# DLRM tower with folded CIN weights: regrouping the batches that transpose the folded weight slices through PSUM into w12

A Trainium2 kernel in raw Bass, reviewed for correctness before it was run.

## The reference

~~~python
import numpy as np
import jax
import jax.numpy as jnp
def _softmax(x, axis=-1):
    return jax.nn.softmax(x, axis=axis)
def _gelu(x):
    return jax.nn.gelu(x, approximate=True)
def _silu(x):
    return jax.nn.silu(x)
def _sigmoid(x):
    return jax.nn.sigmoid(x)
def _layernorm(x, axis=-1, eps=1e-05):
    m = jnp.mean(x, axis=axis, keepdims=True)
    v = jnp.var(x, axis=axis, keepdims=True)
    return (x - m) / jnp.sqrt(v + eps)
def _scatter_add(tgt, idx, src, axis=0):
    return tgt.at[idx].add(src)
def _segment_sum(src, seg, n):
    return jax.ops.segment_sum(src, seg, n)
kernel_name = 'mk_dlrm_tower_d1_rec_r8_32f0d0'
def setup_inputs(seed: int=0):
    np.random.seed(seed)
    _w = jnp.asarray
    def _rec_inputs():
        import jax
        import jax.numpy as jnp
        _tk = jax.random.key(seed)
        dense_ctx = jax.random.normal(jax.random.fold_in(_tk, 190), (512, 16), jnp.float32)
        ids = jnp.stack([jax.random.randint(jax.random.fold_in(_tk, 200 + f), (512,), 0, v, jnp.int32) for f, v in enumerate([1250, 1250, 1000, 1000, 1000, 12500, 12500, 1250, 12500, 1000, 1000, 125000, 125000, 1250, 12500, 12500, 12500, 1000, 125000, 125000, 125000, 12500, 12500, 1000, 125000, 12500])], axis=1)
        tbl_0 = 0.05 * jax.random.normal(jax.random.fold_in(_tk, 500 + 0), (1250, 32), jnp.float32)
        tbl_1 = 0.05 * jax.random.normal(jax.random.fold_in(_tk, 500 + 1), (1250, 32), jnp.float32)
        tbl_2 = 0.05 * jax.random.normal(jax.random.fold_in(_tk, 500 + 2), (1000, 32), jnp.float32)
        tbl_3 = 0.05 * jax.random.normal(jax.random.fold_in(_tk, 500 + 3), (1000, 32), jnp.float32)
        tbl_4 = 0.05 * jax.random.normal(jax.random.fold_in(_tk, 500 + 4), (1000, 32), jnp.float32)
        tbl_5 = 0.05 * jax.random.normal(jax.random.fold_in(_tk, 500 + 5), (12500, 32), jnp.float32)
        tbl_6 = 0.05 * jax.random.normal(jax.random.fold_in(_tk, 500 + 6), (12500, 32), jnp.float32)
        tbl_7 = 0.05 * jax.random.normal(jax.random.fold_in(_tk, 500 + 7), (1250, 32), jnp.float32)
        tbl_8 = 0.05 * jax.random.normal(jax.random.fold_in(_tk, 500 + 8), (12500, 32), jnp.float32)
        tbl_9 = 0.05 * jax.random.normal(jax.random.fold_in(_tk, 500 + 9), (1000, 32), jnp.float32)
        tbl_10 = 0.05 * jax.random.normal(jax.random.fold_in(_tk, 500 + 10), (1000, 32), jnp.float32)
        tbl_11 = 0.05 * jax.random.normal(jax.random.fold_in(_tk, 500 + 11), (125000, 32), jnp.float32)
        tbl_12 = 0.05 * jax.random.normal(jax.random.fold_in(_tk, 500 + 12), (125000, 32), jnp.float32)
        tbl_13 = 0.05 * jax.random.normal(jax.random.fold_in(_tk, 500 + 13), (1250, 32), jnp.float32)
        tbl_14 = 0.05 * jax.random.normal(jax.random.fold_in(_tk, 500 + 14), (12500, 32), jnp.float32)
        tbl_15 = 0.05 * jax.random.normal(jax.random.fold_in(_tk, 500 + 15), (12500, 32), jnp.float32)
        tbl_16 = 0.05 * jax.random.normal(jax.random.fold_in(_tk, 500 + 16), (12500, 32), jnp.float32)
        tbl_17 = 0.05 * jax.random.normal(jax.random.fold_in(_tk, 500 + 17), (1000, 32), jnp.float32)
        tbl_18 = 0.05 * jax.random.normal(jax.random.fold_in(_tk, 500 + 18), (125000, 32), jnp.float32)
        tbl_19 = 0.05 * jax.random.normal(jax.random.fold_in(_tk, 500 + 19), (125000, 32), jnp.float32)
        tbl_20 = 0.05 * jax.random.normal(jax.random.fold_in(_tk, 500 + 20), (125000, 32), jnp.float32)
        tbl_21 = 0.05 * jax.random.normal(jax.random.fold_in(_tk, 500 + 21), (12500, 32), jnp.float32)
        tbl_22 = 0.05 * jax.random.normal(jax.random.fold_in(_tk, 500 + 22), (12500, 32), jnp.float32)
        tbl_23 = 0.05 * jax.random.normal(jax.random.fold_in(_tk, 500 + 23), (1000, 32), jnp.float32)
        tbl_24 = 0.05 * jax.random.normal(jax.random.fold_in(_tk, 500 + 24), (125000, 32), jnp.float32)
        tbl_25 = 0.05 * jax.random.normal(jax.random.fold_in(_tk, 500 + 25), (12500, 32), jnp.float32)
        _rk = jax.random.fold_in(_tk, 7)
        W_top1 = 0.0606339 * jax.random.normal(jax.random.fold_in(_tk, 801), (272, 512), jnp.float32)
        W_top2 = 0.0441942 * jax.random.normal(jax.random.fold_in(_tk, 802), (512, 256), jnp.float32)
        W_top3 = 0.0625 * jax.random.normal(jax.random.fold_in(_tk, 803), (256, 1), jnp.float32)
        b_top1 = jnp.zeros((512,), jnp.float32)
        b_top2 = jnp.zeros((256,), jnp.float32)
        return (dense_ctx, ids, tbl_0, tbl_1, tbl_2, tbl_3, tbl_4, tbl_5, tbl_6, tbl_7, tbl_8, tbl_9, tbl_10, tbl_11, tbl_12, tbl_13, tbl_14, tbl_15, tbl_16, tbl_17, tbl_18, tbl_19, tbl_20, tbl_21, tbl_22, tbl_23, tbl_24, tbl_25, W_top1, b_top1, W_top2, b_top2, W_top3)
    dense_ctx, ids, tbl_0, tbl_1, tbl_2, tbl_3, tbl_4, tbl_5, tbl_6, tbl_7, tbl_8, tbl_9, tbl_10, tbl_11, tbl_12, tbl_13, tbl_14, tbl_15, tbl_16, tbl_17, tbl_18, tbl_19, tbl_20, tbl_21, tbl_22, tbl_23, tbl_24, tbl_25, W_top1, b_top1, W_top2, b_top2, W_top3 = _rec_inputs()
    def _L0_rec_setup():
        import jax, jax.numpy as jnp
        import numpy as np
        M_FIELDS = 26
        H1 = 128
        H2 = 128
        BATCH = 256
        EMB_K = 32
        def _cin_layer(x_prev, x0, W, b):
            return jnp.einsum('bik,bjk,hij->bhk', x_prev, x0, W) + b[None, :, None]
        key = jax.random.key(seed)
        k0, k1, k2, k3, k4 = jax.random.split(key, 5)
        inputs = jax.random.normal(k0, (BATCH, M_FIELDS, EMB_K), dtype=jnp.float32)
        W1 = jax.random.normal(k1, (H1, M_FIELDS, M_FIELDS), dtype=jnp.float32) * 0.05
        b1 = jax.random.normal(k2, (H1,), dtype=jnp.float32) * 0.05
        W2 = jax.random.normal(k3, (H2, H1, M_FIELDS), dtype=jnp.float32) * 0.05
        b2 = jax.random.normal(k4, (H2,), dtype=jnp.float32) * 0.05
        return {'inputs': inputs, 'W1': W1, 'b1': b1, 'W2': W2, 'b2': b2}
    _L0_rec_all = _L0_rec_setup()
    _L0_rec_in = {k: v for k, v in _L0_rec_all.items() if k in ('W1', 'b1', 'W2', 'b2')}
    del _L0_rec_all
    return {'dense_ctx': dense_ctx, 'ids': ids, 'tbl_0': tbl_0, 'tbl_1': tbl_1, 'tbl_2': tbl_2, 'tbl_3': tbl_3, 'tbl_4': tbl_4, 'tbl_5': tbl_5, 'tbl_6': tbl_6, 'tbl_7': tbl_7, 'tbl_8': tbl_8, 'tbl_9': tbl_9, 'tbl_10': tbl_10, 'tbl_11': tbl_11, 'tbl_12': tbl_12, 'tbl_13': tbl_13, 'tbl_14': tbl_14, 'tbl_15': tbl_15, 'tbl_16': tbl_16, 'tbl_17': tbl_17, 'tbl_18': tbl_18, 'tbl_19': tbl_19, 'tbl_20': tbl_20, 'tbl_21': tbl_21, 'tbl_22': tbl_22, 'tbl_23': tbl_23, 'tbl_24': tbl_24, 'tbl_25': tbl_25, 'W_top1': W_top1, 'b_top1': b_top1, 'W_top2': W_top2, 'b_top2': b_top2, 'W_top3': W_top3, 'L0_rec_W1': _L0_rec_in['W1'], 'L0_rec_b1': _L0_rec_in['b1'], 'L0_rec_W2': _L0_rec_in['W2'], 'L0_rec_b2': _L0_rec_in['b2']}
def reference(dense_ctx, ids, tbl_0, tbl_1, tbl_2, tbl_3, tbl_4, tbl_5, tbl_6, tbl_7, tbl_8, tbl_9, tbl_10, tbl_11, tbl_12, tbl_13, tbl_14, tbl_15, tbl_16, tbl_17, tbl_18, tbl_19, tbl_20, tbl_21, tbl_22, tbl_23, tbl_24, tbl_25, W_top1, b_top1, W_top2, b_top2, W_top3, L0_rec_W1, L0_rec_b1, L0_rec_W2, L0_rec_b2):
    import jax
    import jax.numpy as jnp
    def _L0_rec_ref(inputs, W1, b1, W2, b2):
        import jax, jax.numpy as jnp
        import numpy as np
        M_FIELDS = 26
        H1 = 128
        H2 = 128
        BATCH = 256
        EMB_K = 32
        def _cin_layer(x_prev, x0, W, b):
            return jnp.einsum('bik,bjk,hij->bhk', x_prev, x0, W) + b[None, :, None]
        x1 = _cin_layer(inputs, inputs, W1, b1)
        x2 = _cin_layer(x1, inputs, W2, b2)
        res = jnp.concatenate([x1, x2], axis=1)
        return jnp.sum(res, axis=-1)
    e = jnp.stack([tbl_0[ids[:, 0]], tbl_1[ids[:, 1]], tbl_2[ids[:, 2]], tbl_3[ids[:, 3]], tbl_4[ids[:, 4]], tbl_5[ids[:, 5]], tbl_6[ids[:, 6]], tbl_7[ids[:, 7]], tbl_8[ids[:, 8]], tbl_9[ids[:, 9]], tbl_10[ids[:, 10]], tbl_11[ids[:, 11]], tbl_12[ids[:, 12]], tbl_13[ids[:, 13]], tbl_14[ids[:, 14]], tbl_15[ids[:, 15]], tbl_16[ids[:, 16]], tbl_17[ids[:, 17]], tbl_18[ids[:, 18]], tbl_19[ids[:, 19]], tbl_20[ids[:, 20]], tbl_21[ids[:, 21]], tbl_22[ids[:, 22]], tbl_23[ids[:, 23]], tbl_24[ids[:, 24]], tbl_25[ids[:, 25]]], axis=1)
    z = _L0_rec_ref(e, L0_rec_W1, L0_rec_b1, L0_rec_W2, L0_rec_b2)
    z = z.reshape(z.shape[0], -1)
    h = jnp.concatenate([z, dense_ctx], axis=1)
    h = jnp.maximum(h @ W_top1 + b_top1, 0.0)
    h = jnp.maximum(h @ W_top2 + b_top2, 0.0)
    y = h @ W_top3
    return y
_drawn_inputs = setup_inputs
def setup_inputs(seed=0):
    import zlib
    import numpy as np
    out = dict(_drawn_inputs(seed))
    spreads = {'b_top1': (0.0, 0.8), 'b_top2': (0.0, 0.8)}
    factors = {'tbl_0': 8.0,
     'tbl_1': 8.0,
     'tbl_2': 8.0,
     'tbl_3': 8.0,
     'tbl_4': 8.0,
     'tbl_5': 8.0,
     'tbl_6': 8.0,
     'tbl_7': 8.0,
     'tbl_8': 8.0,
     'tbl_9': 8.0,
     'tbl_10': 8.0,
     'tbl_11': 8.0,
     'tbl_12': 8.0,
     'tbl_13': 8.0,
     'tbl_14': 8.0,
     'tbl_15': 8.0,
     'tbl_16': 8.0,
     'tbl_17': 8.0,
     'tbl_18': 8.0,
     'tbl_19': 8.0,
     'tbl_20': 8.0,
     'tbl_21': 7.526,
     'tbl_22': 8.0,
     'tbl_23': 8.0,
     'tbl_24': 8.0,
     'tbl_25': 8.0,
     'L0_rec_W1': 8.0,
     'L0_rec_W2': 3.983,
     'dense_ctx': 6.003}
    for name, (base, spread) in spreads.items():
        noise = np.random.default_rng([zlib.crc32(name.encode()), seed]).standard_normal(out[name].shape)
        drawn = base * np.exp(spread * noise) if base else spread * noise
        out[name] = jnp.asarray(drawn.astype(out[name].dtype))
    for name, factor in factors.items():
        out[name] = (out[name] * factor).astype(out[name].dtype)
    return out
~~~

## The kernel before

This version read memory that it had not written, or went out of bounds:

~~~text
RuntimeError: Attempt to read data for psum tensor h1_ps (id: 6) accessed memory that's partially uninitialized
~~~

~~~python
from contextlib import ExitStack
import concourse.bass as bass
from concourse import mybir
F32 = mybir.dt.float32
I32 = mybir.dt.int32
ALU = mybir.AluOpType
ACT = mybir.ActivationFunctionType
P = 128
QUARTERS = 4
ROWS = P // QUARTERS
def tri(j):
    return j * (j + 1) // 2
def chunks_of_pairs(fields):
    cuts, j0, room = [], 0, P - 1
    for j in range(fields + 1):
        if j == fields or tri(j + 1) - tri(j0) > room:
            cuts.append((j0, j))
            j0, room = j, P
    return cuts
def dlrm_tower(nc, dense, ids, tables, W_top1, b_top1, W_top2, b_top2, W_top3, W1, b1, W2, b2, out):
    BATCH, ND = dense.shape
    NF = ids.shape[1]
    K = tables[0].shape[1]
    H = W1.shape[0]
    H1, H2 = W_top2.shape
    BLOCKS = BATCH // P
    assert H == P and K == P // QUARTERS and BATCH % P == 0 and H1 % P == 0 and H2 % P == 0
    M1, M2 = H1 // P, H2 // P
    HALF = NF // 2
    CH = chunks_of_pairs(NF)
    assert len(CH) == 3
    NCH = len(CH)
    PAIRS = [tri(b) - tri(a) + (c == 0) for c, (a, b) in enumerate(CH)]
    CONST = PAIRS[0] - 1
    LS = [NF + 1 - a for a, _ in CH]
    LOFF = [sum(LS[:c]) for c in range(NCH)]
    WIDE = [n * QUARTERS for n in LS]
    PER = [4, 8, 8]
    assert all(n * w <= 512 for n, w in zip(PER, WIDE))
    GROUPS = [ROWS // n for n in PER]
    GOFF = [sum(GROUPS[:c]) for c in range(NCH)]
    NG = sum(GROUPS)
    RING = 4
    PARTS = [0, NF // 3, 2 * NF // 3, NF]
    CUTS = [0, HALF, NF - 3, NF]
    LOW = HALF * HALF
    FW = LOW + (NF - HALF) * NF + 1
    def pos(a, b):
        return a * HALF + b if a < HALF else LOW + (a - HALF) * NF + b
    with ExitStack() as ctx:
        def sb(name, shape, dt=F32):
            return ctx.enter_context(nc.sbuf_tensor(name, shape, dt))
        def bank(name):
            return ctx.enter_context(nc.psum_tensor(name, [P, 512], F32))
        def sem(name):
            return ctx.enter_context(nc.semaphore(name))
        idx = sb("idx", [P, BLOCKS, NF], I32)
        idx_now = sb("idx_now", [P, NF], I32)
        emb = sb("emb", [P, NF, K])
        embT = sb("embT", [P, ROWS, NF])
        diag = sb("diag", [P, ROWS, NF + 1, QUARTERS])
        pairs = [sb(f"pairs{c}", [P, ROWS, PAIRS[c]]) for c in range(NCH)]
        T = sb("T", [P, sum(LS), P])
        w1_nat = sb("w1_nat", [P, NF, NF])
        w1f = sb("w1f", [P, FW])
        F = sb("F", [P, NF, FW])
        room_a = sb("room_a", [P, sum(LS) * P])
        w2_nat = room_a[:, 0:H * NF].rearrange("p (i l) -> p i l", l=NF)
        w12 = room_a[:, :].rearrange("p (l h) -> p l h", h=P)
        TRI = sum(PAIRS[c] * LS[c] for c in range(NCH))
        room_b = sb("room_b", [P, max(TRI, NF * H)])
        w2t = room_b[:, 0:NF * H].rearrange("p (l h) -> p l h", h=H)
        toff = [sum(PAIRS[d] * LS[d] for d in range(c)) for c in range(NCH)]
        w12t = [room_b[:, toff[c]:toff[c] + PAIRS[c] * LS[c]].rearrange("p (l n) -> p l n", n=PAIRS[c])
                for c in range(NCH)]
        top1 = sb("top1", [P, 2, H1])
        top1d = sb("top1d", [ND + 1, H1])
        top2 = sb("top2", [P, M1, H2])
        top3 = sb("top3", [P, M2])
        b2_sb = sb("b2_sb", [P, 1])
        kb2 = sb("kb2", [P, 1])
        bt2 = sb("bt2", [P, M2])
        dense_nat = sb("dense_nat", [P, BLOCKS, ND + 1])
        denseT = sb("denseT", [ND + 1, BLOCKS, P])
        ident = sb("ident", [P, P])
        z = sb("z", [P, 2, P])
        h1 = sb("h1", [P, M1, P])
        h2 = sb("h2", [P, M2, P])
        y = sb("y", [1, P])
        ring = [bank(f"ring{n}") for n in range(RING)]
        z_ps = bank("z_ps")
        h1_ps = bank("h1_ps")
        h2_ps = bank("h2_ps")
        turn_ps = bank("turn_ps")
        y_ps = h2_ps[0:1, M2 * P:(M2 + 1) * P]
        s_ids = sem("s_ids")
        s_w1 = sem("s_w1")
        s_w2 = sem("s_w2")
        s_dense = sem("s_dense")
        s_top = sem("s_top")
        s_ident0 = sem("s_ident0")
        s_ident = sem("s_ident")
        s_idx = sem("s_idx")
        s_emb = [sem(f"s_emb{f}") for f in range(NF)]
        s_room = sem("s_room")
        s_set = sem("s_set")
        s_w1f0 = sem("s_w1f0")
        s_w1f = sem("s_w1f")
        s_turned = sem("s_turned")
        s_pairs = sem("s_pairs")
        s_fold = sem("s_fold")
        s_w12t = sem("s_w12t")
        s_kb2 = sem("s_kb2")
        s_diag = sem("s_diag")
        s_dT_ps = sem("s_dT_ps")
        s_dT = sem("s_dT")
        s_w2t_ps = sem("s_w2t_ps")
        s_w2t = sem("s_w2t")
        s_F_ps = sem("s_F_ps")
        s_F = sem("s_F")
        s_w12_ps = sem("s_w12_ps")
        s_w12 = sem("s_w12")
        s_T_ps = sem("s_T_ps")
        s_T = sem("s_T")
        s_z_ps = sem("s_z_ps")
        s_z = sem("s_z")
        s_h1_ps = sem("s_h1_ps")
        s_h1 = sem("s_h1")
        s_h2_ps = sem("s_h2_ps")
        s_h2 = sem("s_h2")
        s_y_ps = sem("s_y_ps")
        s_y = sem("s_y")
        s_out = sem("s_out")
        SLICES = [(c, n) for c in range(NCH) for n in range(LS[c])]
        W12_BATCHES = [SLICES[n:n + 4] for n in range(0, len(SLICES), 4)]
        W2_BATCHES = [range(n, min(n + 4, NF)) for n in range(0, NF, 4)]
        NTOP = 7
        block = ctx.enter_context(nc.Block())
        @block.sync
        def _(sp):
            sp.dma_start(idx[:, :, :], ids.rearrange("(q p) f -> p q f", p=P)).then_inc(s_ids, 16)
            sp.dma_start(w1_nat[:, :, :], W1).then_inc(s_w1, 16)
            sp.dma_start(w1f[:, FW - 1:FW], b1.rearrange("(p o) -> p o", o=1)).then_inc(s_w1, 16)
            sp.dma_start(room_a[0:P // 2, 0:H * NF], W2.rearrange("h i l -> h (i l)")[0:P // 2, :]).then_inc(s_w2, 16)
            sp.dma_start(dense_nat[:, :, 0:ND], dense.rearrange("(q p) d -> p q d", p=P)).then_inc(s_dense, 16)
            sp.dma_start(top1[:, :, :], W_top1[0:2 * P, :].rearrange("(c p) n -> p c n", p=P)).then_inc(s_top, 16)
            sp.dma_start(top1d[0:ND, :], W_top1[2 * P:2 * P + ND, :]).then_inc(s_top, 16)
            sp.dma_start(top1d[ND:ND + 1, :], b_top1.rearrange("(o n) -> o n", o=1)).then_inc(s_top, 16)
            sp.dma_start(top2[:, :, :], W_top2.rearrange("(c p) n -> p c n", p=P)).then_inc(s_top, 16)
            sp.dma_start(b2_sb[:, :], b2.rearrange("(p o) -> p o", o=1)).then_inc(s_top, 16)
            with nc.allow_non_contiguous_dma(reason="a few hundred words"):
                sp.dma_start(bt2[:, :], b_top2.rearrange("(c p) -> p c", p=P)).then_inc(s_top, 16)
                sp.dma_start(top3[:, :], W_top3.rearrange("(c p) o -> p (c o)", p=P)).then_inc(s_top, 16)
            with nc.sync.Fori(0, BLOCKS) as b:
                sp.wait_ge(s_y, b + 1)
                sp.dma_start(out[bass.ds(b * P, P), :].rearrange("p o -> o p"), y[:, :]).then_inc(s_out, 16)
            sp.wait_ge(s_out, 16 * BLOCKS)
        @block.gpsimd
        def _(pool):
            nc.gpsimd.memset(ident[:, :], 0.0).then_inc(s_ident0, 1)
            pool.wait_ge(s_ident0, 1)
            nc.gpsimd.affine_select(out=ident[:, :], in_=ident[:, :], compare_op=ALU.not_equal, fill=1.0, base=0,
                                    pattern=[[-1, P]], channel_multiplier=1).then_inc(s_ident, 1)
            pool.wait_ge(s_ids, 16)
            def gathers(b, later):
                for part in range(len(PARTS) - 1):
                    f0, f1 = PARTS[part], PARTS[part + 1]
                    if later:
                        pool.wait_ge(s_turned, b * NF - NF + f1)
                        pool.sem_inc(s_room, 1)
                    ids_now = (idx[:, bass.ds(b, 1), f0:f1].rearrange("p o f -> p (o f)") if later
                               else idx[:, b, f0:f1])
                    nc.gpsimd.tensor_copy(idx_now[:, f0:f1], ids_now).then_inc(s_idx, 1)
                    pool.wait_ge(s_idx, b * (len(PARTS) - 1) + part + 1)
                    if later:
                        pool.sem_inc(s_room, 1)
                    for f in range(f0, f1):
                        nc.gpsimd.indirect_dma_start(emb[:, f, :], None, tables[f],
                                                     bass.IndirectOffsetOnAxis(ap=idx_now[:, f:f + 1], axis=0)
                                                     ).then_inc(s_emb[f], 16)
            gathers(0, False)
            with nc.gpsimd.Fori(1, BLOCKS) as b:
                gathers(b, True)
        @block.scalar
        def _(act):
            act.dma_start(room_a[P // 2:P, 0:H * NF], W2.rearrange("h i l -> h (i l)")[P // 2:P, :]).then_inc(s_w2, 16)
            act.wait_ge(s_dT_ps, 1)
            nc.scalar.copy(denseT[:, :, :].rearrange("p b (r q) -> p b q r", q=QUARTERS),
                           h1_ps[0:ND + 1, :].rearrange("p (b q r) -> p b q r", b=BLOCKS, q=QUARTERS)).then_inc(s_dT, 1)
            for n, batch in enumerate(W2_BATCHES):
                act.wait_ge(s_w2t_ps, n + 1)
                nc.scalar.copy(w2t[:, batch[0]:batch[-1] + 1, :],
                               ring[n % 2][:, 0:len(batch) * P].rearrange("p (l h) -> p l h", h=P)).then_inc(s_w2t, 1)
            for c in range(NF):
                act.wait_ge(s_F_ps, c + 1)
                nc.scalar.copy(F[:, c, :], ring[2 + c % 2][:, 0:FW]).then_inc(s_F, 1)
            act.wait_ge(s_top, 16 * NTOP)
            nc.scalar.mul(kb2[:, :], b2_sb[:, :], float(K)).then_inc(s_kb2, 1)
            def spread(b):
                for part in range(len(CUTS) - 1):
                    f0, f1 = CUTS[part], CUTS[part + 1]
                    act.wait_ge(s_turned, NF * b + f1)
                    for q in range(QUARTERS):
                        quarter = slice(q * ROWS, (q + 1) * ROWS)
                        last = nc.scalar.copy(diag[quarter, :, f0:f1, q], embT[quarter, :, f0:f1])
                    last.then_inc(s_diag, 1)
            def keep_T(b, c):
                for g in range(GROUPS[c]):
                    n = GOFF[c] + g
                    act.wait_ge(s_T_ps, NG * b + n + 1)
                    src = ring[n % RING][0:PAIRS[c], 0:PER[c] * WIDE[c]].rearrange(
                        "p (r l q) -> p l r q", r=PER[c], q=QUARTERS)
                    dst = T[0:PAIRS[c], LOFF[c]:LOFF[c] + LS[c],
                            g * PER[c] * QUARTERS:(g + 1) * PER[c] * QUARTERS].rearrange(
                        "p l (r q) -> p l r q", q=QUARTERS)
                    nc.scalar.copy(dst, src).then_inc(s_T, 1)
            def keep_z(b):
                act.wait_ge(s_z_ps, b + 1)
                nc.scalar.copy(z[:, 0, :], z_ps[:, 0:P])
                nc.scalar.activation(z[:, 1, :], z_ps[:, P:2 * P], ACT.Identity, bias=kb2[:, 0:1]).then_inc(s_z, 1)
            def relu1(b):
                act.wait_ge(s_h1_ps, b + 1)
                nc.scalar.activation(h1[:, :, :], h1_ps[:, 0:M1 * P].rearrange("p (m n) -> p m n", n=P),
                                     ACT.Relu).then_inc(s_h1, 1)
            def relu2(b):
                act.wait_ge(s_h2_ps, b + 1)
                for m in range(M2):
                    last = nc.scalar.activation(h2[:, m, :], h2_ps[:, m * P:(m + 1) * P], ACT.Relu, bias=bt2[:, m:m + 1])
                last.then_inc(s_h2, 1)
            def keep_y(b, later=True):
                act.wait_ge(s_y_ps, b + 1)
                if later:
                    act.wait_ge(s_out, 16 * b)
                nc.scalar.copy(y[:, :].rearrange("p (q r) -> p r q", q=QUARTERS),
                               y_ps.rearrange("p (r q) -> p r q", q=QUARTERS)).then_inc(s_y, 1)
            act.wait_ge(s_set, 1)
            spread(0)
            for c in range(NCH):
                keep_T(0, c)
            for n, batch in enumerate(W12_BATCHES):
                act.wait_ge(s_w12_ps, n + 1)
                nc.scalar.copy(w12[:, 4 * n:4 * n + len(batch), :],
                               (turn_ps if n % 2 else h1_ps)[:, 0:len(batch) * P].rearrange(
                                   "p (l h) -> p l h", h=P)).then_inc(s_w12, 1)
            act.wait_ge(s_kb2, 1)
            keep_z(0)
            spread(1)
            keep_T(1, 0)
            relu1(0)
            keep_T(1, 1)
            relu2(0)
            keep_T(1, 2)
            keep_y(0, False)
            with nc.scalar.Fori(1, BLOCKS - 1) as b:
                keep_z(b)
                spread(b + 1)
                keep_T(b + 1, 0)
                relu1(b)
                keep_T(b + 1, 1)
                relu2(b)
                keep_T(b + 1, 2)
                keep_y(b)
            keep_z(BLOCKS - 1)
            relu1(BLOCKS - 1)
            relu2(BLOCKS - 1)
            keep_y(BLOCKS - 1)
        @block.vector
        def _(dve):
            nc.vector.memset(diag[:, :, :, :], 0.0)
            nc.vector.memset(dense_nat[:, :, ND:ND + 1], 1.0)
            nc.vector.memset(pairs[0][:, :, CONST:CONST + 1], 1.0).then_inc(s_set, 1)
            dve.wait_ge(s_set, 1)
            for q in range(QUARTERS):
                last = nc.vector.memset(diag[q * ROWS:(q + 1) * ROWS, :, NF, q], 1.0)
            last.then_inc(s_set, 1)
            dve.wait_ge(s_w1, 32)
            low = w1f[:, 0:LOW].rearrange("p (a b) -> p a b", b=HALF)
            high = w1f[:, LOW:FW - 1].rearrange("p (a b) -> p a b", b=NF)
            turned = w1_nat[:, :, :].rearrange("p a b -> p b a")
            nc.vector.tensor_tensor(low, w1_nat[:, 0:HALF, 0:HALF], turned[:, 0:HALF, 0:HALF], ALU.add)
            nc.vector.tensor_tensor(high, w1_nat[:, HALF:NF, :], turned[:, HALF:NF, :], ALU.add).then_inc(s_w1f0, 1)
            flat = w1_nat[:, :, :].rearrange("p a b -> p (a b)")
            dve.wait_ge(s_w1f0, 1)
            nc.vector.tensor_copy(w1f[:, 0:LOW:HALF + 1], flat[:, 0:HALF * (NF + 1) - NF:NF + 1])
            nc.vector.tensor_copy(w1f[:, LOW + HALF:FW - 1:NF + 1],
                                  flat[:, HALF * (NF + 1):NF * NF:NF + 1]).then_inc(s_w1f, 1)
            def turn(b, f):
                dve.wait_ge(s_emb[f], 16 * (b + 1))
                nc.vector.transpose(embT[:, :, f], emb[:, f, :]).then_inc(s_turned, 1)
            def multiply(b, j):
                c = [n for n in range(NCH) if CH[n][0] <= j < CH[n][1]][0]
                at = tri(j) - tri(CH[c][0])
                dve.wait_ge(s_turned, NF * b + j + 1)
                last = nc.vector.tensor_tensor(pairs[c][:, :, at:at + j + 1], embT[:, :, 0:j + 1],
                                               embT[:, :, j:j + 1].to_broadcast([P, ROWS, j + 1]), ALU.mult)
                if j == CH[c][1] - 1:
                    last.then_inc(s_pairs, 1)
            def products(b, later):
                for f in range(NF + 1):
                    if f < NF:
                        if later and f in CUTS:
                            dve.wait_ge(s_diag, 3 * b - 2 + CUTS.index(f))
                        turn(b, f)
                    if f > 0:
                        for c in range(NCH):
                            if later and f - 1 == CH[c][0]:
                                dve.wait_ge(s_T_ps, NG * b - NG + GOFF[c] + GROUPS[c])
                        multiply(b, f - 1)
            products(0, False)
            dve.wait_ge(s_F, NF)
            for c in range(NCH):
                for j in range(*CH[c]):
                    j0 = CH[c][0]
                    at = tri(j) - tri(j0)
                    w = w12t[c]
                    nc.vector.tensor_copy(w[:, j - j0:NF - j0, at + j:at + j + 1], F[:, j:NF, pos(j, j):pos(j, j) + 1])
                    nc.vector.tensor_copy(w[:, NF - j0, at:at + j + 1], w1f[:, pos(j, 0):pos(j, j) + 1])
                    for l0, l1 in ((j, HALF), (max(j, HALF), NF)):
                        if j > 0 and l0 < l1:
                            step = pos(l0 + 1, 0) - pos(l0, 0) if l1 - l0 > 1 else 1
                            nc.vector.tensor_tensor(
                                w[:, l0 - j0:l1 - j0, at:at + j], F[:, l0:l1, pos(j, 0):pos(j, j)],
                                F[:, 0:j, pos(l0, j):pos(l1 - 1, j) + 1:step].rearrange("p i l -> p l i"), ALU.add)
            nc.vector.tensor_copy(w12t[0][:, 0:NF, CONST:CONST + 1], F[:, :, FW - 1:FW])
            nc.vector.tensor_copy(w12t[0][:, NF, CONST:CONST + 1], w1f[:, FW - 1:FW]).then_inc(s_fold, 1)
            dve.wait_ge(s_fold, 1)
            for c in range(NCH):
                for j in range(*CH[c]):
                    j0 = CH[c][0]
                    at = tri(j) - tri(j0)
                    w = w12t[c]
                    for l0, l1 in ((j + 1, HALF), (max(j + 1, HALF), NF)):
                        if l0 < l1:
                            step = NF if l0 >= HALF else HALF
                            rows = F[:, j, pos(l0, 0):pos(l1 - 1, 0) + step].rearrange("p (l i) -> p l i", i=step)
                            part = w[:, l0 - j0:l1 - j0, at:at + j + 1]
                            last = nc.vector.tensor_tensor(part, part, rows[:, :, 0:j + 1], ALU.add)
            last.then_inc(s_w12t, 1)
            with nc.vector.Fori(1, BLOCKS) as b:
                products(b, True)
        @block.tensor
        def _(pe):
            pe.wait_ge(s_ident, 1)
            pe.wait_ge(s_dense, 16)
            pe.wait_ge(s_set, 1)
            for b in range(BLOCKS):
                last = nc.tensor.transpose(h1_ps[0:ND + 1, b * P:(b + 1) * P], dense_nat[:, b, :], ident[:, :])
            last.then_inc(s_dT_ps, 1)
            pe.wait_ge(s_w2, 32)
            for n, batch in enumerate(W2_BATCHES):
                if n >= 2:
                    pe.wait_ge(s_w2t, n - 1)
                for l in batch:
                    last = nc.tensor.transpose(ring[n % 2][:, (l - batch[0]) * P:(l - batch[0] + 1) * P],
                                               w2_nat[:, :, l], ident[:, :])
                last.then_inc(s_w2t_ps, 1)
            pe.wait_ge(s_w1f, 1)
            for c in range(NF):
                pe.wait_ge(s_w2t, c // 4 + 1)
                if c >= 2:
                    pe.wait_ge(s_F, c - 1)
                nc.tensor.matmul(ring[2 + c % 2][:, 0:FW], w2t[:, c, :], w1f[:, :],
                                 start=True, stop=True).then_inc(s_F_ps, 1)
            def sums(b, c, first=False):
                pe.wait_ge(s_pairs, NCH * b + c + 1)
                if c == 0:
                    pe.wait_ge(s_diag, (len(CUTS) - 1) * (b + 1))
                for g in range(GROUPS[c]):
                    n = GOFF[c] + g
                    if not first or n >= RING:
                        pe.wait_ge(s_T, NG * b + n - RING + 1)
                    for i in range(PER[c]):
                        r = g * PER[c] + i
                        last = nc.tensor.matmul(
                            ring[n % RING][0:PAIRS[c], i * WIDE[c]:(i + 1) * WIDE[c]], pairs[c][:, r, :],
                            diag[:, r, CH[c][0]:NF + 1, :], start=True, stop=True)
                    last.then_inc(s_T_ps, 1)
            def weigh(b):
                for c in range(NCH):
                    pe.wait_ge(s_T, NG * b + GOFF[c] + GROUPS[c])
                    n = PAIRS[c]
                    at = LOFF[c] + LS[c] - 1
                    nc.tensor.matmul(z_ps[:, 0:P], w12[0:n, at, :], T[0:n, at, :], start=(c == 0), stop=(c == NCH - 1))
                for c in range(NCH):
                    n = PAIRS[c]
                    for at in range(LOFF[c], LOFF[c] + LS[c] - 1):
                        last = nc.tensor.matmul(z_ps[:, P:2 * P], w12[0:n, at, :], T[0:n, at, :],
                                                start=(at == 0), stop=(at == sum(LS) - 2))
                last.then_inc(s_z_ps, 1)
            def layer1(b, dense_block):
                pe.wait_ge(s_z, b + 1)
                for m in range(M1):
                    o = h1_ps[:, m * P:(m + 1) * P]
                    cols = slice(m * P, (m + 1) * P)
                    nc.tensor.matmul(o, top1d[:, cols], dense_block, start=True, stop=False)
                    nc.tensor.matmul(o, top1[:, 0, cols], z[:, 0, :], start=False, stop=False)
                    last = nc.tensor.matmul(o, top1[:, 1, cols], z[:, 1, :], start=False, stop=True)
                last.then_inc(s_h1_ps, 1)
            def layer2(b):
                pe.wait_ge(s_h1, b + 1)
                for m in range(M2):
                    for c in range(M1):
                        last = nc.tensor.matmul(h2_ps[:, m * P:(m + 1) * P], top2[:, c, m * P:(m + 1) * P], h1[:, c, :],
                                                start=(c == 0), stop=(c == M1 - 1))
                last.then_inc(s_h2_ps, 1)
            def layer3(b):
                pe.wait_ge(s_h2, b + 1)
                for m in range(M2):
                    last = nc.tensor.matmul(y_ps, top3[:, m:m + 1], h2[:, m, :], start=(m == 0), stop=(m == M2 - 1))
                last.then_inc(s_y_ps, 1)
            pe.wait_ge(s_F, NF)
            pe.wait_ge(s_set, 2)
            for c in range(NCH):
                sums(0, c, True)
            pe.wait_ge(s_w12t, 1)
            pe.wait_ge(s_dT, 1)
            for n, batch in enumerate(W12_BATCHES):
                if n >= 2:
                    pe.wait_ge(s_w12, n - 1)
                for i, (c, l) in enumerate(batch):
                    last = nc.tensor.transpose((turn_ps if n % 2 else h1_ps)[0:PAIRS[c], i * P:(i + 1) * P],
                                               w12t[c][:, l, :], ident[:, :])
                last.then_inc(s_w12_ps, 1)
            pe.wait_ge(s_w12, len(W12_BATCHES))
            pe.wait_ge(s_top, 16 * NTOP)
            with nc.tensor.Fori(0, BLOCKS - 1) as b:
                weigh(b)
                sums(b + 1, 0)
                layer1(b, denseT[:, bass.ds(b, 1), :].rearrange("p o n -> p (o n)"))
                sums(b + 1, 1)
                layer2(b)
                sums(b + 1, 2)
                layer3(b)
            weigh(BLOCKS - 1)
            layer1(BLOCKS - 1, denseT[:, BLOCKS - 1, :])
            layer2(BLOCKS - 1)
            layer3(BLOCKS - 1)
def kernel(**inputs):
    import numpy as np
    import concourse.bacc as bacc
    from concourse.bass_utils import run_bass_kernel_spmd as run
    nc = bacc.Bacc("TRN2", target_bir_lowering=False, num_devices=1)
    arrays, aps = {}, {}
    for name, value in inputs.items():
        a = np.ascontiguousarray(value)
        arrays[f"in_{name}"] = a
        aps[name] = nc.dram_tensor(f"in_{name}", a.shape, mybir.dt.from_np(a.dtype), kind="ExternalInput").ap()
    batch, fields = aps["ids"].shape
    out = nc.dram_tensor("out_y", (batch, 1), F32, kind="ExternalOutput").ap()
    dlrm_tower(nc, aps["dense_ctx"], aps["ids"], [aps[f"tbl_{f}"] for f in range(fields)],
               aps["W_top1"], aps["b_top1"], aps["W_top2"], aps["b_top2"], aps["W_top3"],
               aps["L0_rec_W1"], aps["L0_rec_b1"], aps["L0_rec_W2"], aps["L0_rec_b2"], out)
    return run(nc, [arrays], core_ids=[0]).results[0]["out_y"]
~~~

## The change

The kernel folds both CIN layers into one symmetric weight per (pair, field), so each block of 128 rows needs only triple products `T`, a weighted sum and a three-layer MLP. The folded weights are built as `w12t` with outputs on partitions, then turned on TensorE in batches of up to four slices and copied by ScalarE into `w12`. The change makes every batch stay within one chunk of pairs, so the transposes and the copy cover the same `0:PAIRS[c]` partitions. The copy then reads exactly the PSUM rows that the batch wrote and stores them at `LOFF[c] + ls[0]`.

~~~diff
--- before.py
+++ after.py
@@ -130,10 +130,9 @@
         s_h2 = sem("s_h2")
         s_y_ps = sem("s_y_ps")
         s_y = sem("s_y")
         s_out = sem("s_out")
-        SLICES = [(c, n) for c in range(NCH) for n in range(LS[c])]
-        W12_BATCHES = [SLICES[n:n + 4] for n in range(0, len(SLICES), 4)]
+        W12_BATCHES = [(c, range(n, min(n + 4, LS[c]))) for c in range(NCH) for n in range(0, LS[c], 4)]
         W2_BATCHES = [range(n, min(n + 4, NF)) for n in range(0, NF, 4)]
         NTOP = 7
         block = ctx.enter_context(nc.Block())
         @block.sync
@@ -236,12 +235,12 @@
             act.wait_ge(s_set, 1)
             spread(0)
             for c in range(NCH):
                 keep_T(0, c)
-            for n, batch in enumerate(W12_BATCHES):
+            for n, (c, ls) in enumerate(W12_BATCHES):
                 act.wait_ge(s_w12_ps, n + 1)
-                nc.scalar.copy(w12[:, 4 * n:4 * n + len(batch), :],
-                               (turn_ps if n % 2 else h1_ps)[:, 0:len(batch) * P].rearrange(
+                nc.scalar.copy(w12[0:PAIRS[c], LOFF[c] + ls[0]:LOFF[c] + ls[-1] + 1, :],
+                               (turn_ps if n % 2 else h1_ps)[0:PAIRS[c], 0:len(ls) * P].rearrange(
                                    "p (l h) -> p l h", h=P)).then_inc(s_w12, 1)
             act.wait_ge(s_kb2, 1)
             keep_z(0)
             spread(1)
@@ -413,12 +412,12 @@
             for c in range(NCH):
                 sums(0, c, True)
             pe.wait_ge(s_w12t, 1)
             pe.wait_ge(s_dT, 1)
-            for n, batch in enumerate(W12_BATCHES):
+            for n, (c, ls) in enumerate(W12_BATCHES):
                 if n >= 2:
                     pe.wait_ge(s_w12, n - 1)
-                for i, (c, l) in enumerate(batch):
+                for i, l in enumerate(ls):
                     last = nc.tensor.transpose((turn_ps if n % 2 else h1_ps)[0:PAIRS[c], i * P:(i + 1) * P],
                                                w12t[c][:, l, :], ident[:, :])
                 last.then_inc(s_w12_ps, 1)
             pe.wait_ge(s_w12, len(W12_BATCHES))
~~~

## The check

The check is the build for the chip, then a run in the instruction-level simulator with its race detector on. The run must end, and the outputs must be finite and agree with the reference within bounds. The ways it can end:

A. it passes
B. a data race: two accesses to the same memory (SBUF, PSUM or DRAM) that nothing orders, a PSUM bank conflict among them
C. a semaphore race: a wait that different increments can meet, or an increment or clear that is not ordered with a wait and can change what the wait sees
D. deadlock or hang: instructions wait on each other for ever, whether the build finds the cycle, the simulator stops, or the run times out
E. NaN or inf turns up in an output or on the way
F. wrong values: finite, but they differ from the reference by more than the check allows
G. a read of memory that was never written or still holds another tile's data, or an access out of bounds
H. the build refuses the kernel: no space, an operand or instruction that the hardware rules do not allow, or a check of the builder such as low-precision accumulation
I. the chip stops the program with an error

## The review, before the run

Sizes: `CH` = (0,15), (15,21), (21,26); `PAIRS` = 121, 111, 120; `LS` = 27, 12, 6; `LOFF` = 0, 27, 39. `W12_BATCHES` has 7 + 3 + 2 = 12 entries, the same count as before.

**The changed copy.** A batch writes `[0:PAIRS[c], i * P:(i + 1) * P]` for every `l` in `ls`, and ScalarE reads `[0:PAIRS[c], 0:len(ls) * P]`. These match, including the short batches of 3 and 2. `weigh` reads only `w12[0:n, at, :]`, so rows above `PAIRS[c]` are not needed. The earlier PSUM read is cured.

**Semaphores of this phase.** Batch n waits `s_w12 >= n - 1`, so the copy of batch n-2 has left the same bank. `pe.wait_ge(s_w12, len(W12_BATCHES))` waits for 12 increments of 12. `s_dT` protects the first reuse of `h1_ps`. `w12` overlays `w2_nat`, but ScalarE has already waited for all seven `s_w2t_ps`. Safe.

**What the transposes read: least trust.** Each one reads a whole slice `w12t[c][:, l, :]`, all `PAIRS[c]` columns. The fold writes pair block j only for fields l >= j:
- `w[:, j - j0:NF - j0, at + j:at + j + 1]` starts at j.
- The sums run over `((j, HALF), (max(j, HALF), NF))`.
- The second pass starts at j + 1.
- The `NF` slice and the `CONST` column are complete.

Entries with j0 <= l < j are never written, and no memset touches `room_b`.

For chunk 0, `w12t[0]` is `room_b[:, 0:3267]`. That lies inside `w2t`, which is `room_b[:, 0:3328]`, so the holes hold old `w2t` values. Those reads are of written memory, so batches 0 to 6 run without complaint. The values are still wrong: slice l=0 has 119 junk rows (1 to 119), and `T` there is a nonzero triple product.

For chunk 1, `w12t[1]` starts at column 3267. Its slice 0 (field 15) spans 3267 to 3377. The fold writes only the j=15 block, 3267 to 3282, and old `w2t` reaches 3327. Columns 3328 to 3377, pairs 61 to 110, have never been written by anything. The first transpose of batch 7 reads them on all 128 partitions. Chunk 2 has the same holes. The old version stopped at the ScalarE copy of batch 0, before reaching this point.

**Later phases, blocks 0 to 3.**
- `T`: `keep_T(b + 1, 0)` follows `keep_z(b)`, which waits for the end of `weigh(b)`. Safe.
- `z_ps`, `z`: `layer1(b)` waits `s_z`, and `relu1(b)` precedes `keep_z(b + 1)`. Safe.
- `h1_ps`, `h1`, `h2_ps`, `h2`: each is closed by the `s_h1`, `s_h2_ps` or `s_h2` wait of the next stage. Safe.
- `y_ps` shares the bank of `h2_ps`. `layer2(b + 1)` follows `layer1(b + 1)`, whose `s_z` wait puts it after `keep_y(b)`. Safe.
- `y`: `s_out >= 16 * b` leaves no store in flight. Safe.
- Ring: `s_T >= NG * b + n - RING + 1` is the previous user of the slot. Safe.
- `embT`: spread of block b-1, part i, leaves `s_diag` at 3b - 2 + i, exactly the wait in `products`. `turn(2, 0)` overwrites a column that `multiply(1, 25)` reads with only DVE program order between them. This is a small doubt, and it comes after batch 7.
- `z_ps` accumulation groups in one bank run one after the other, so a later `start=True` harms nothing.

**Numerics.** The folded coefficients for i <= j <= l are right. The formula needs zeros where l < j, and nothing supplies them.

The first failure should be the TensorE read of never-written `room_b` in batch 7. If the simulator let that read through, NaN would follow. If the bytes happened to be finite, the values would be wrong.

Chances: A 2%, B 3%, C 1%, D 1%, E 11%, F 6%, G 74%, H 1%, I 1%.
Forecast: G.

## The result

The version produced NaN or inf.

~~~text
NonfiniteError: turn_ps has 29312 nan elements, 51.57657657657657%
~~~

## The repair

A later version passed the same check. Against the failing version:

~~~diff
--- before.py
+++ after.py
@@ -295,6 +295,8 @@
                 if j == CH[c][1] - 1:
                     last.then_inc(s_pairs, 1)
             def products(b, later):
+                if later:
+                    dve.wait_ge(s_pairs, NCH * b)
                 for f in range(NF + 1):
                     if f < NF:
                         if later and f in CUTS:
@@ -312,6 +314,8 @@
                     j0 = CH[c][0]
                     at = tri(j) - tri(j0)
                     w = w12t[c]
+                    if j > j0:
+                        nc.vector.memset(w[:, 0:j - j0, at:at + j + 1], 0.0)
                     nc.vector.tensor_copy(w[:, j - j0:NF - j0, at + j:at + j + 1], F[:, j:NF, pos(j, j):pos(j, j) + 1])
                     nc.vector.tensor_copy(w[:, NF - j0, at:at + j + 1], w1f[:, pos(j, 0):pos(j, j) + 1])
                     for l0, l1 in ((j, HALF), (max(j, HALF), NF)):
~~~

## Which parts matter

Each of these was run through the same check:

- only the part of the repair at lines 298 to 298 (from `for f in range(NF + 1):`) of the failing version: produced NaN or inf, as before
- only the part of the repair at lines 315 to 315 (from `nc.vector.tensor_copy(w[:, j - j0:NF - j0, at + j:at + j + 1], F[:, j:`) of the failing version: failed with a data race ("RaceCondition: Single-core race (core 0) / WRITE(embT) without proper synchronization with prior op READ(embT) which is DVE instruction #265, but this WRITE is only synchronized with DVE instructions through #264. / Prior Instruction I-1080 : DVE TensorTensor wait:S[s_turned]>=R[DVE_tmp_1077] out=[dt.float32@pairs2_set+69:[[3840, 128], [120, 32], [1, 25]]] in=[dt.float32@embT_set:[[832, 128], [26, 32], [1, 25]], dt.float32@embT_set+24:[[832, 128], [26, 32], [0, 25]]] op=AluOpType.mult ")

## Why

**The fault.** The fold writes the block of pair field j only into the slices of fields l >= j and the `NF` slice. `nc.vector.tensor_copy(w[:, j - j0:NF - j0, at + j:at + j + 1], ...)` starts at j, and the sums run over `((j, HALF), (max(j, HALF), NF))`. The second pass starts at j + 1. Entries with j0 <= l < j belong to products that are counted elsewhere, so they must be zero, and no line writes them. The transpose then reads the whole slice, `w12t[c][:, l, :]`, holes included.

**Where it shows.** For chunk 0, `w12t[0]` is columns 0 to 3266 of `room_b`. All of these lie inside `w2t`, columns 0 to 3327, which ScalarE filled earlier. Its holes are therefore stale but finite, and batches 0 to 6 raise nothing.

Chunk 1 starts at column 3267 with 111 columns per slice. Its blocks j = 15 to 20 begin at 0, 16, 33, 51, 70 and 90. Batch 7 is odd, so it uses `turn_ps`, with slices 0 to 3:

- Slice 0 has holes 16 to 110. Rows 16 to 60 still hold `w2t`, and 61 to 110 were never written: 50.
- Slice 1 has holes 33 to 110: 78.
- Slice 2 has holes 51 to 110: 60.
- Slice 3 has holes 70 to 110: 41.

That makes 229 rows of 128 elements, or 29312. The ScalarE copy covers 111 x 512 = 56832 elements, and the ratio is 51.5766 %. Both figures equal the message. The whole batch is the denominator, whereas a single transpose writes 111 x 128, so the NaN was probably reported at that copy. Unwritten SBUF was read as NaN, and TensorE carried it into PSUM.

The regrouping of `W12_BATCHES` did not cause this. The holes were in the previous version too, which stopped earlier on its read of `h1_ps`.

**The repair.** `nc.vector.memset(w[:, 0:j - j0, at:at + j + 1], 0.0)` writes exactly the missing entries for every j > j0. It is a cure, because zero is the value the formula needs there. It also replaces the stale `w2t` values of chunk 0, which the NaN check could not see. With the wait alone the NaN remained, and with the memset alone none was reported.

**The second fault.** With the memset alone the run stopped on a race over `embT`. In `products`, `turn(b, 25)` is followed by `multiply(b, 24)` and `multiply(b, 25)`. The named reader writes `pairs2` at +69 with width 25, and tri(24) - tri(21) = 69, so it is `multiply(b, 24)`.

Counting DVE datapath instructions from 1 with the memsets gives 63 up to the end of `products(0, False)` and 151 in the fold. In the trip b = 1, `turn(1, 25)` is then #264 and `multiply(1, 24)` is #265. The next writer of the columns it reads is `turn(2, 0)`. The latest DVE instruction that DVE has waited for by then is #264, through the `s_turned` wait of `multiply(1, 25)`. The first `s_T_ps` wait of trip 2 comes at f = 1, after `turn(2, 0)`.

`dve.wait_ge(s_pairs, NCH * b)` waits for the increment of `multiply(b - 1, 25)`, the last instruction of the previous block. That orders both late reads before the new write. It has nothing to do with the NaN.

**Not settled.** A version with the wait, chunk 0 left unzeroed and chunks 1 and 2 zeroed was not run. By the code it would give finite wrong values.

## On a chip

Yes, by the code: chunk 0's holes hold old `w2t` values that really were written, so the outputs would be wrong, and chunks 1 and 2 would add whatever bytes the SBUF held. For the unordered `embT` read and write nothing shown settles the harm; the Trainium skill's page "VectorE: DVE Perf Modes" warns that the pipeline drain does not make a same-engine read-after-write safe, but it gives no measurement of a write after a read.

## The review in hindsight

The review found the cause and the place: unwritten entries with l < j, chunk 0 hidden by old `w2t`, and the first visible harm in batch 7 at rows 61 to 110 of slice 0. It chose another letter.

The step that went wrong is "The first failure should be the TensorE read of never-written `room_b` in batch 7." It assumed that this TensorE read of unwritten SBUF is refused as the earlier read of `h1_ps` was. That earlier message came at the ScalarE copy of batch 0, whereas here TensorE transposes read `room_b`. Here unwritten SBUF held NaN, the transposes' read of it went through, and the NaN surfaced downstream. The review named this outcome, "If the simulator let that read through, NaN would follow", and gave it 11%.

Its remark on "only DVE program order" between `turn(2, 0)` and the late multiply was also right. The run with the memset alone stopped there, although the message names `multiply(1, 24)` where the review named `multiply(1, 25)`.

## What to carry to other kernels

When a buffer is filled block by block in a triangular pattern and then read as whole rows, list the entries that no block writes and find the line that zeroes them. If the buffer overlays an older one, work out how far the old data reaches, because stale finite values hide the hole from a NaN check. Forecast by memory: here a partial read of PSUM was refused outright, while unwritten SBUF came through as NaN. After the first fault, check also the loop's back edge, where a late read of one trip and the first write of the next on the same engine may have nothing but program order between them; here a wait on a semaphore raised by the last reader ordered them.
